# Two-batch transformer block with masked, biased attention and routed expert layers

A Trainium2 kernel in raw Bass, and a series of changes to it. Each change is traced through the code, then its result is given.

The kernel carries two batches of 512 tokens through adapters, normalisation, masked and biased attention, a feed-forward layer and eight gated experts. Attention runs as 32 units (eight head groups of four query tiles), with biases in a six-slot ring and scores in PSUM banks. Twelve of the 14 steps that close batch 0 are spread over the attention loop by `FINISH_AT`, and the last two follow it; those of batch 1 are spread over the first seven of the expert loop's 16 passes. Each expert product splits its weights and its input values into a rounded high part and a rest, made by the scalar engine and by the Pool or vector engine. Each engine follows its own program, and counted semaphores order every hand-over between engines and from loads.

## The inputs

The reference program's inputs, by name, type and shape:

~~~text
x: float32 [2, 512, 128]
itok_B_0_15: int32 [2]
condB_theta: float32 [2]
condB_phi: float32 [2]
itok_B_34_63: int32 [2]
fside_Bx16xSxS_0: float32 [2, 16, 512, 512]
itok_B_6_14: int32 [2]
mask_Bx1xSxS_bk0: bool [2, 1, 512, 512]
L0_cond_down_W: float32 [32, 128]
L0_cond_down_b: float32 [32]
L0_cond_up_W: float32 [128, 32]
L0_cond_up_b: float32 [128]
L0_cond_expert_W: float32 [16, 32, 32]
L0_cond_expert_b: float32 [16, 32]
L0_cond_domain_emb: float32 [16, 32]
L0_cond_ln_gamma: float32 [128]
L0_cond_ln_beta: float32 [128]
L2_cond_W_ada: float32 [128, 256]
L2_cond_b_ada: float32 [256]
L2_cond_Wq: float32 [128, 128]
L2_cond_bq: float32 [128]
L2_cond_Wk: float32 [128, 128]
L2_cond_bk: float32 [128]
L2_cond_Wv: float32 [128, 128]
L2_cond_bv: float32 [128]
L2_cond_Wo: float32 [128, 128]
L2_cond_bo: float32 [128]
L2_cond_W1: float32 [128, 512]
L2_cond_b1: float32 [512]
L2_cond_W2: float32 [512, 128]
L2_cond_b2: float32 [128]
L2_cond_g2: float32 [128]
L2_cond_beta2: float32 [128]
L3_cond_ln_g: float32 [128]
L3_cond_ln_b: float32 [128]
L3_cond_subj_emb: float32 [32, 64]
L3_cond_hyp_w1: float32 [64, 128]
L3_cond_hyp_b1: float32 [128]
L3_cond_hyp_w2: float32 [128, 128]
L3_cond_hyp_b2: float32 [128]
L3_cond_sty_w1: float32 [128, 64]
L3_cond_sty_b1: float32 [64]
L3_cond_sty_w2: float32 [64, 256]
L3_cond_sty_b2: float32 [256]
L3_cond_router_w: float32 [128, 8]
L3_cond_exp_w1: float32 [8, 128, 512]
L3_cond_exp_b1: float32 [8, 512]
L3_cond_exp_w2: float32 [8, 512, 128]
L3_cond_exp_b2: float32 [8, 128]
~~~

## The kernel

This version passes the check below. Parts that the changes do not touch are left out, as marked.

~~~python
import math
from contextlib import ExitStack
import numpy as np
import concourse.bass as bass
from concourse import mybir
from concourse.alu_op_type import AluOpType as ALU
F32 = mybir.dt.float32
BF16 = mybir.dt.bfloat16
F32R = mybir.dt.float32r
I32 = mybir.dt.int32
U8 = mybir.dt.uint8
ACT = mybir.ActivationFunctionType
AX_X = mybir.AxisListType.X
P = 128
B, S, D = 2, 512, 128
TOK = B * S
NT = TOK // P
QT = S // P
A = 32
E0 = 16
NH, DH = 16, 8
HG = 4
NG = B * NH // HG
FF = 512
FT = FF // P
NE = 8
SUBJ, SE = 32, 64
VW = DH + 1
PARTS = 3
PRODUCTS = 8
UNITS = NG * QT
RING = 6
LAG = 5
LN_EPS = 1e-5
MASKED = -1e30
ROUND = 1.5 * 2.0 ** 23
TWO_PI = (6.28125, 0.00193500518798828125, 2 * math.pi - 6.28125 - 0.00193500518798828125)
PI_BELOW = 3.1415925
EARLY = (("ident", P), ("freq", 1), ("iota16", E0), ("row", 1), ("down", A))
LATE = (("w_ada", 2 * D), ("b_ada", 2), ("wq", D), ("wk", D), ("wv", D), ("wo", D), ("bq", 1), ("bk", 1),
        ("g2", 1), ("beta2", 1), ("ln_g", 1), ("ln_b", 1), ("router", NE), ("hyp_w2", D), ("hyp_b1", 1),
        ("hyp_b2", 1), ("sty_w1", D // 2), ("sty_b2", 2), ("b1", FT), ("exp_b1", NE * FT), ("w1", FF), ("w2", FF))
PACK32 = (("expert_w", E0 * A), ("expert_b", E0), ("emb", E0), ("down_b", 1), ("subj", SE), ("eye", A))
PACK64 = (("hyp_w1", D), ("sty_b1", 1), ("sty_w2", 2 * D))
ROWS = (("gamma", D), ("beta", D), ("bv", D), ("bo", D), ("b2", D))
(TURN_CTX0, TURN_CTX1, TURN_BACK, PROJECT, TURN_H, FF1_0, FF1_1, FF1_2, FF1_3, FF2, TURN_H3, ROUTE, TURN_GATES,
 GATED_BIAS) = STEPS = range(14)
FINISH_AT = (43, 45, 47, 49, 52, 54, 56, 58, 60, 62, 65, 67)
FINISH = {at: step for step, at in enumerate(FINISH_AT)}
def width(columns):
    return sum(n for _, n in columns)
def columns_of(tile, columns):
    out, at = {}, 0
    for name, n in columns:
# ... lines 55 to 57 left out
def build(nc, x_t, early_d, late_d, pack32_d, up_d, pack64_d, rows_d, ids_d, ang_d, bias_d, mask_d,
          w1_d, w2_d, eb2_d, out_d):
    with ExitStack() as ctx:
        def sb(name, shape, dt=F32):
            return ctx.enter_context(nc.sbuf_tensor(name, shape, dt))
        def sem(name):
            return ctx.enter_context(nc.semaphore(name))
        def sems(name, n=B):
            return [sem(f"{name}{i}") for i in range(n)]
        bank = [ctx.enter_context(nc.psum_tensor(f"bank{i}", [P, 512], F32)) for i in range(8)]
        score_ps, turned_ps, ctx_ps, aux_ps = bank[0:4], bank[4:6], bank[6], bank[7]
        q_dram = nc.dram_tensor("q_parts", (B, PRODUCTS, D, S), BF16).ap()
        k_dram = nc.dram_tensor("k_parts", (B, PRODUCTS, D, S), BF16).ap()
# ... lines 71 to 118 left out
        with ExitStack() as scope:
            def shared(name, shape, dt=F32):
                return scope.enter_context(nc.sbuf_tensor(name, shape, dt))
# ... lines 122 to 143 left out
        rot_a, rot_b, rot_c = (flat[:, 13312 + 256 * i:13568 + 256 * i].rearrange("p (b d) -> p b d", b=B)
                               for i in range(3))
        swapped = flat[:, 14336:14336 + NT * D].rearrange("p (t d) -> p t d", t=NT)
        def rounded(ap):
            return ap.bitcast(F32R)
        in_xt = sems("in_xt")
        in_early, in_ids, in_angles, in_p32, in_up, in_rows, in_late, in_p64, in_mask, in_eb2 = (
            sem(n) for n in ("in_early", "in_ids", "in_angles", "in_p32", "in_up", "in_rows", "in_late", "in_p64",
                             "in_mask", "in_eb2"))
        bias_in = sems("bias_in", RING)
        experts_in = sems("experts_in", NE)
        stacks_out = sems("stacks_out")
        stack_in = sems("stack_in", NH // HG)
        dve_step, pool_step = sem("dve_step"), sem("pool_step")
# ... lines 158 to 177 left out
                              "ff_half", "ff_ready", "ff2_done", "t_var", "t_rstd", "route_in",
                              "logits_done", "logit_max", "logit_exp", "comb_ready", "comb_turned", "comb_t_ready",
                              "eb2_done", "base_added"))
        gates_hi, gates_ready, h3_hi, h3_ready, y_copied, y_turned, y_added = (
            sems(n) for n in ("gates_hi", "gates_ready", "h3_hi", "h3_ready", "y_copied", "y_turned",
                              "y_added"))
        (eight_ready, w_hi_ready, w_ready, gate_done, gate_copied, up_e_done, hid_gated, hid_hi_ready, hid_ready,
         down_e_done, out_written) = (
            sem(n) for n in ("eight_ready", "w_hi_ready", "w_ready", "gate_done", "gate_copied", "up_e_done",
                             "hid_gated", "hid_hi_ready", "hid_ready", "down_e_done", "out_written"))
        block = ctx.enter_context(nc.Block())
        def wait(eng, semaphore, value):
            if value > 0:
                eng.wait_ge(semaphore, value)
        def chained(eng, semaphore):
            count = [0]
            def link(instruction):
                count[0] += 1
                instruction.then_inc(semaphore, 1)
                eng.wait_ge(semaphore, count[0])
            return link
        def half(b):
            return slice(QT * b, QT * b + QT)
        def tokens(b):
            return slice(S * b, S * b + S)
        def seeded_by_vector(unit, j):
            if j == 2:
                return unit % 2 == 1 if unit < UNITS // B else 2 * unit >= FINISH_AT[TURN_H]
            return j == 0
# ... lines 207 to 218 left out
        def _(sp):
            sp.dma_start(early[:, :], early_d).then_inc(in_early, 16)
            for b in range(B):
                sp.dma_start(xt[:, tokens(b)], x_t[:, tokens(b)]).then_inc(in_xt[b], 16)
            sp.dma_start(up[:, :], up_d).then_inc(in_up, 16)
            sp.dma_start(rows[:, :], rows_d.partition_broadcast(P)).then_inc(in_rows, 16)
            sp.dma_start(late[:, :], late_d).then_inc(in_late, 16)
            sp.dma_start(pack64[:, :], pack64_d).then_inc(in_p64, 16)
            sp.dma_start(mask[:, :, :].rearrange("p (b t) k -> p b t k", b=B),
                         mask_d.rearrange("b (t p) k -> p b t k", p=P)).then_inc(in_mask, 16)
            def load_bias(unit):
                group, tile, slot = unit // QT, unit % QT, unit % RING
                sp.dma_start(ring[:, slot, :, :],
                             bias_d[group, :, tile * P:(tile + 1) * P, :].rearrange("h p k -> p h k")
                             ).then_inc(bias_in[slot], 16)
            def write_parts(b):
                for level, arrived in enumerate((part_hi, part_mid, part_lo)):
                    for kind, dram in enumerate((q_dram, k_dram)):
                        sp.wait_ge(arrived, 2 * b + kind + 1)
                        rows_of = (range(PARTS * level, min(PARTS * level + PARTS, PRODUCTS)) if kind == 0
                                   else range(level, PRODUCTS, PARTS))
                        dest = dram[b, rows_of.start:rows_of.stop:rows_of.step]
                        source = parts[b][:, kind, level:level + 1, :].to_broadcast([P, len(rows_of), S])
                        sp.dma_start(dest.rearrange("r d s -> d r s"), source).then_inc(stacks_out[b], 16)
            def load_stack(group):
                b, g = group // (NH // HG), group % (NH // HG)
# ... lines 245 to 249 left out
            for u in range(RING):
                load_bias(u)
            sp.dma_start(eb2[:, :], eb2_d).then_inc(in_eb2, 16)
            write_parts(0)
            sp.wait_ge(stacks_out[0], 16 * 2 * PARTS)
            load_stack(0)
            load_stack(1)
            write_parts(1)
            load_stack(2)
            load_stack(3)
            sp.wait_ge(stacks_out[1], 16 * 2 * PARTS)
            for u in range(RING, UNITS):
                sp.wait_ge(tr_done, HG * (u - RING + 1))
                load_bias(u)
                group = (u + RING) // QT
                if (u + RING) % QT == 0 and NH // HG <= group < NG:
                    sp.wait_ge(qk_done, HG * QT * (group - NH // HG + 1))
                    load_stack(group)
            sp.wait_ge(pv_done, QT * (NG - 1))
            for e in range(NE):
                sp.dma_start(w_e[:, e, 0, :], w1_d[e]).then_inc(experts_in[e], 16)
                sp.dma_start(w_e[:, e, 1, :].rearrange("p (f d) -> p f d", f=FT),
                             w2_d[e].rearrange("(f p) d -> p f d", p=P)).then_inc(experts_in[e], 16)
            for b in range(B):
                sp.wait_ge(y_added[b], 1)
                sp.dma_start(out_d[b].rearrange("(t p) d -> p t d", p=P), xn[:, half(b), :]).then_inc(out_written, 16)
            sp.wait_ge(out_written, 32)
        @block.gpsimd
        def _(pool):
# ... lines 279 to 282 left out
            pool.wait_ge(ids_ready, 1)
            pool.wait_ge(in_early, 16)
            link(pool.tensor_scalar(trig_x[:, 0:2], trig_x[:, 0:2], C["freq"], 0.0, ALU.mult, ALU.add))
            link(pool.tensor_scalar(trig_k, trig_x, 1 / (2 * math.pi), ROUND, ALU.mult, ALU.add))
# ... lines 287 to 297 left out
            pool.tensor_copy(trig[:, 6:10], trig_k[:, 2:6]).then_inc(trig_ready, 1)
            pool.wait_ge(in_rows, 16)
            pool.wait_ge(sin_done, 1)
            link(pool.tensor_scalar(neg_sin, trig[:, 2:6], -1.0, 0.0, ALU.mult, ALU.add))
# ... lines 302 to 335 left out
            pool.memset(v_all[:, :, :, :, :], 1.0).then_inc(v_pad, 1)
            pool.wait_ge(in_mask, 16)
            pool.tensor_scalar(diag_masked[:, :], ident, MASKED, 0.0, ALU.mult, ALU.add)
            pool.tensor_copy(mask_bf[:, :, :], mask[:, half(1), :]).then_inc(mask_bf_ready, 1)
            def shift(unit, j):
                slot, n = unit % RING, (unit % RING) * HG + j
                pool.wait_ge(sum_done, HG * unit + j + 1)
                pool.tensor_scalar(ring[:, slot, j, :], ring[:, slot, j, :], -1.0, row_max[:, n:n + 1],
                                   ALU.mult, ALU.add).then_inc(shift_done, 1)
            def finish(b, step):
                if step in (PROJECT, FF2):
                    inverse_root(b, 2 if step == PROJECT else 3)
                if step == TURN_H3:
                    pool.wait_ge(t_var[b], 1)
                    pool.tensor_tensor(t_coef[:, 0, b:b + 1], t_coef[:, 0, b:b + 1], minus_half[:, 0:1], ALU.pow
                                       ).then_inc(t_rstd[b], 1)
            for s in range(UNITS + LAG):
                for j in range(HG):
                    if s < UNITS:
                        shift(s, j)
                    if j % 2 and 2 * s + j // 2 - 1 in FINISH:
                        finish(0, FINISH[2 * s + j // 2 - 1])
            def rests(e):
                for layer in range(2):
                    pool.wait_ge(w_hi_ready, 2 * e + layer + 1)
                    pool.tensor_tensor(rounded(w_rest[:, e, layer, :]), w_e[:, e, layer, :], w_hi[:, e, layer, :],
                                       ALU.subtract).then_inc(w_ready, 1)
            rests(0)
            rests(1)
            for c in range(B * NE):
                if c + 2 < NE:
                    rests(c + 2)
                for step in STEPS[2 * c:2 * c + 2]:
                    finish(1, step)
        @block.scalar
        def _(act):
            act.dma_start(ids_i[:, :], ids_d.partition_broadcast(P)).then_inc(in_ids, 16)
            act.dma_start(angles[:, :], ang_d.partition_broadcast(P)).then_inc(in_angles, 16)
            act.dma_start(pack32[:, :], pack32_d).then_inc(in_p32, 16)
            act.wait_ge(in_p32, 16)
            for b in range(B):
                act.wait_ge(down_done, b + 1)
# ... lines 378 to 381 left out
            act.wait_ge(sin_done, 1)
            act.activation(silu_e, trig[:, 0:2], ACT.Exp, scale=-1.0).then_inc(silu_exp_done, 1)
            def root(b, n):
                act.wait_ge(var_ready[b], n + 1)
                act.activation(rstd[:, half(b)], rstd[:, half(b)], ACT.Sqrt).then_inc(rstd_ready[b], 1)
            root(0, 0)
            act.wait_ge(in_late, 16)
            act.wait_ge(in_p64, 16)
            ps = bank[6]
            act.wait_ge(hyp_mm, 1)
            act.activation(seT, ps[0:SE, 0:2], ACT.Copy).then_inc(hyp_in, 1)
            act.wait_ge(hyp_mm, 2)
            act.activation(hid1, ps[:, 2:4], ACT.Relu, bias=L["hyp_b1"]).then_inc(hyp_in, 1)
            act.wait_ge(hyp_mm, 3)
            act.activation(hid2, ps[:, 4:6], ACT.Identity, bias=L["hyp_b2"]).then_inc(hyp_in, 1)
            act.wait_ge(hyp_mm, 4)
            act.activation(hid3, ps[0:SE, 6:8], ACT.Relu, bias=W64["sty_b1"]).then_inc(hyp_in, 1)
            act.wait_ge(hyp_mm, 5)
            act.activation(gam, ps[:, 8:10], ACT.Identity, bias=L["sty_b2"][:, 0:1])
# ... lines 401 to 424 left out
            def seed(unit, j):
                if unit == 0:
                    act.wait_ge(primed, 1)
                    act.wait_ge(in_mask, 16)
                else:
                    act.wait_ge(sum_done, HG * (unit - 1) + j + 1)
                act.activation(score_ps[j][:, :], mask[:, unit // (NG // B * QT) * QT + unit % QT, :], ACT.Copy,
                               scale=MASKED).then_inc(seeded[j], 1)
            def exp(unit, j):
# ... lines 434 to 439 left out
                act.activation(probs[:, group % 2, j, :, qt * P:(qt + 1) * P],
                               turned_ps[j % 2][:, :].rearrange("p (k q) -> p k q", k=QT),
                               ACT.Exp, scale=-1.0).then_inc(exp_done, 1)
            def copy_ctx(group):
                act.wait_ge(pv_done, QT * (group + 1))
                if group >= NG // B:
                    act.wait_ge(ctx_turned[0], 2)
                act.activation(ctx_t[:, group % (NG // B), :], ctx_ps[:, :], ACT.Copy).then_inc(ctx_copied, 1)
            def finish(b, step):
                if step == TURN_BACK:
                    act.wait_ge(ctx_back[b], 1)
                    wait(act, wo_done[0], b)
                    act.activation(ctx_nt[:, :], aux_ps[:, :], ACT.Copy).then_inc(ctx_back_copied[b], 1)
                if step in (TURN_H, TURN_H3):
                    scale, offset = (L["g2"], L["beta2"]) if step == TURN_H else (L["ln_g"], L["ln_b"])
                    act.wait_ge(turned[b], 2 if step == TURN_H else 3)
                    act.activation(h_t[:, :], aux_ps[:, :], ACT.Identity, bias=offset, scale=scale
                                   ).then_inc(affine_done[b], 1)
                if step in (FF1_0, FF1_1, FF1_2, FF1_3):
                    f = step - FF1_0
                    act.wait_ge(ff1_done[b], f + 1)
                    wait(act, ff_ready[b], f - 1)
                    act.activation(ff_g[:, f % 2, :], aux_ps[:, :], ACT.Tanh, bias=b1_tanh[:, f:f + 1], scale=0.851)
                    wait(act, ff2_done[0], b)
                    act.activation(ff_a[:, f, :], aux_ps[:, :], ACT.Identity, bias=b1_half[:, f:f + 1], scale=0.5
                                   ).then_inc(ff_half[b], 1)
                if step == ROUTE:
                    act.wait_ge(route_in[b], 1)
                    act.wait_ge(tr_done, HG * UNITS)
                    act.activation(rounded(h3_parts[:, b, 0, :]), h3_t[:, tokens(b)], ACT.Copy).then_inc(h3_hi[b], 1)
                    act.wait_ge(logit_max[b], 1)
                    act.activation(route[:, 1, half(b), :], route[:, 0, half(b), :], ACT.Exp).then_inc(logit_exp[b], 1)
                if step == TURN_GATES:
                    act.wait_ge(comb_t_ready[b], 1)
                    wait(act, gate_done, NE * b)
                    act.activation(rounded(gates[:, 0, :]), comb_t[:, tokens(b)], ACT.Copy).then_inc(gates_hi[b], 1)
            for j in range(HG):
                if not seeded_by_vector(0, j):
                    seed(0, j)
            for s in range(UNITS + LAG):
                if s % QT == 1 and s >= 2 * QT:
                    copy_ctx(s // QT - 2)
                for j in range(HG):
                    if 1 <= s <= UNITS:
                        exp(s - 1, j)
                    if s + 1 < UNITS and not seeded_by_vector(s + 1, j) and not seeded_by_tensor(s + 1, j):
# ... lines 486 to 488 left out
                if s % QT == 2 and s // QT < NG:
                    group = s // QT
                    wait(act, pv_done, QT * (group - 1))
                    act.wait_ge(v_ready, group // (NG // B) + 1)
                    act.wait_ge(v_pad, 1)
                    act.activation(v_st[:, group % 2, :, :, 0:VW].rearrange("p k h c -> p (k h) c"),
                                   v_all[:, group, :, :, :].rearrange("p k h c -> p (k h) c"),
                                   ACT.Copy).then_inc(v_staged, 1)
            copy_ctx(NG - 1)
            def high_parts(e):
                act.wait_ge(experts_in[e], 32)
                act.wait_ge(pv_done, QT * NG)
                for layer in range(2):
                    act.activation(rounded(w_hi[:, e, layer, :]), w_e[:, e, layer, :], ACT.Copy
                                   ).then_inc(w_hi_ready, 1)
            def copy_gate(c):
                act.wait_ge(gate_done, c + 1)
                wait(act, hid_gated, (c - 1) * FT)
                act.activation(gate[:, c % 2, :], bank[6][:, :], ACT.Copy).then_inc(gate_copied, 1)
            def hidden(c):
                for f in range(FT):
                    act.wait_ge(hid_gated, c * FT + f + 1)
                    act.activation(rounded(hid_hi[:, c % 2, f, :]), hid[:, c % 2, f, :], ACT.Relu
                                   ).then_inc(hid_hi_ready, 1)
            def copy_y(b):
                act.wait_ge(down_e_done, NE * (b + 1))
                wait(act, y_turned[0], b)
                act.activation(y_t[:, :], bank[4 + b][:, :], ACT.Copy).then_inc(y_copied[b], 1)
            high_parts(0)
            high_parts(1)
            for step in STEPS[len(FINISH_AT):]:
                finish(0, step)
            copy_gate(0)
            for c in range(B * NE):
                if c + 2 < NE:
                    high_parts(c + 2)
                if c + 1 < B * NE:
                    copy_gate(c + 1)
                hidden(c)
                if c == NE:
                    copy_y(0)
                for step in STEPS[2 * c:2 * c + 2]:
# ... lines 531 to 533 left out
        def _(pe):
            def turn(b, dest):
                for t in range(QT):
                    last = pe.transpose(dest[:, t * P:(t + 1) * P], zn[:, QT * b + t, :], ident)
                last.then_inc(turned[b], 1)
            pe.wait_ge(in_early, 16)
            for b in range(B):
                pe.wait_ge(in_xt[b], 16)
                pe.matmul(bank[b][0:A, :], C["down"], xt[:, tokens(b)], start=True, stop=True).then_inc(down_done, 1)
            for b in range(B):
                for t in range(QT):
                    at = (QT * b + t) * P
                    pe.matmul(bank[4 + b][:, t * P:(t + 1) * P], xt[:, at:at + P], ident, start=(t == 0), stop=False,
                              skip_group_check=True)
            pe.wait_ge(in_up, 16)
            pe.wait_ge(ones_ready, 1)
            for b in range(B):
# ... lines 551 to 554 left out
                pe.wait_ge(expert_ready, b + 1)
                for t in range(QT):
                    at = (QT * b + t) * P
                    last = pe.matmul(bank[4 + b][:, t * P:(t + 1) * P], ad_e[:, at:at + P], up[:, :],
                                     start=False, stop=(t == QT - 1), skip_group_check=True)
                last.then_inc(up_done, 1)
            pe.wait_ge(in_late, 16)
            pe.wait_ge(silu_ready, 1)
            for i in range(2):
                last = pe.matmul(bank[7][:, 2 * i:2 * i + 2], L["w_ada"][:, i * D:(i + 1) * D], silu,
                                 start=True, stop=True)
            last.then_inc(ada_done, 1)
            pe.wait_ge(in_p32, 16)
            pe.wait_ge(in_p64, 16)
            steps = ((SE, W32["subj"], style_hot[0:SUBJ, :]), (P, W64["hyp_w1"], seT), (P, L["hyp_w2"], hid1),
                     (SE, L["sty_w1"], hid2))
            for i, (m, w, x) in enumerate(steps):
                pe.wait_ge(hyp_in, i + 1)
                pe.matmul(bank[6][0:m, 2 * i:2 * i + 2], w, x, start=True, stop=True).then_inc(hyp_mm, 1)
            pe.wait_ge(hyp_in, 5)
# ... lines 575 to 619 left out
            def values(group, k):
# ... lines 621 to 627 left out
                last.then_inc(pv_done, 1)
            def finish(b, step):
                if step in (TURN_CTX0, TURN_CTX1):
                    part = step - TURN_CTX0
                    pe.wait_ge(ctx_copied, NG // B * (b + 1))
                    wait(pe, ctx_scaled[b], part)
                    wait(pe, base_added[0], b)
                    kept = ident.rearrange("p (h c) -> p h c", c=32)[:, :, 0:VW]
                    for t in range(2):
                        at = (2 * part + t) * P
                        for g in range(NH // HG):
                            to = (t * (NH // HG) + g) * HG * VW
                            last = pe.matmul(aux_ps[:, to:to + HG * VW].rearrange("p (h c) -> p h c", c=VW),
                                             ctx_t[:, g, at:at + P], kept, start=True, stop=True)
                    last.then_inc(ctx_turned[b], 1)
                if step == TURN_BACK:
                    pe.wait_ge(ctx_scaled[b], 2)
                    for t in range(QT):
                        last = pe.transpose(aux_ps[:, t * P:(t + 1) * P], ctx_n[:, t, :], ident)
                    last.then_inc(ctx_back[b], 1)
                if step == PROJECT:
                    pe.wait_ge(ctx_back_copied[b], 1)
                    for t in range(QT):
                        at, dest = (QT * b + t) * P, aux_ps[:, t * P:(t + 1) * P]
                        pe.matmul(dest, xt[:, at:at + P], ident, start=True, stop=False)
                        last = pe.matmul(dest, ctx_nt[:, t * P:(t + 1) * P], L["wo"], start=False, stop=True)
                    last.then_inc(wo_done[b], 1)
                if step in (TURN_H, TURN_H3):
                    pe.wait_ge(norm_ready[b], 3 if step == TURN_H else 4)
                    turn(b, aux_ps)
                if step in (FF1_0, FF1_1, FF1_2, FF1_3):
                    f = step - FF1_0
                    pe.wait_ge(affine_done[b], 2)
                    wait(pe, ff_half[b], f)
                    pe.matmul(aux_ps[:, :], L["w1"][:, f * P:(f + 1) * P], h_t[:, :], start=True, stop=True
                              ).then_inc(ff1_done[b], 1)
                if step == FF2:
                    pe.wait_ge(ff_ready[b], FT)
                    for t in range(QT):
                        for f in range(FT):
                            last = pe.matmul(aux_ps[:, t * P:(t + 1) * P], ff_a[:, f, t * P:(t + 1) * P],
                                             L["w2"][:, f * P:(f + 1) * P], start=(f == 0), stop=(f == FT - 1))
                    last.then_inc(ff2_done[b], 1)
                if step == ROUTE:
                    pe.wait_ge(route_in[b], 1)
                    for t in range(QT):
                        last = pe.matmul(aux_ps[:, t * NE:(t + 1) * NE], h3_t[:, (QT * b + t) * P:(QT * b + t + 1) * P],
                                         L["router"], start=True, stop=True)
                    last.then_inc(logits_done[b], 1)
                if step == TURN_GATES:
                    pe.wait_ge(comb_ready[b], 1)
                    for t in range(QT):
                        last = pe.transpose(aux_ps[0:NE, t * P:(t + 1) * P], route[:, 11, QT * b + t, :], ident)
                    last.then_inc(comb_turned[b], 1)
                if step == GATED_BIAS:
                    pe.wait_ge(comb_t_ready[b], 1)
                    pe.wait_ge(in_eb2, 16)
                    for t in range(QT):
                        last = pe.matmul(aux_ps[:, t * P:(t + 1) * P], comb_t[:, (QT * b + t) * P:(QT * b + t + 1) * P],
                                         eb2[:, :], start=True, stop=True)
                    last.then_inc(eb2_done[b], 1)
# ... lines 689 to 702 left out
            def product(out, w, w_rest, x, x_rest, first, last):
                pe.matmul(out, rounded(w), rounded(x), start=first, stop=False)
                pe.matmul(out, rounded(w_rest), rounded(x), start=False, stop=False)
                return pe.matmul(out, rounded(w), rounded(x_rest), start=False, stop=last)
            def spread_gates(c):
                b, e = c // NE, c % NE
                pe.wait_ge(gates_ready[b], 1)
                pe.wait_ge(eight_ready, 1)
                wait(pe, gate_copied, c)
                row = rounded(eight[:, e:e + 1]).to_broadcast([NE, P])
                pe.matmul(bank[6][:, :], row, rounded(gates[:, 0, :]), start=True, stop=False)
                pe.matmul(bank[6][:, :], row, rounded(gates[:, 1, :]), start=False, stop=True).then_inc(gate_done, 1)
            def layer1(c):
                b, e = c // NE, c % NE
                pe.wait_ge(h3_ready[b], 1)
                pe.wait_ge(w_ready, 2 * e + 1)
                if c == 0:
                    pe.wait_ge(sum_done, HG * UNITS)
                for f in range(FT):
                    wait(pe, hid_gated, (c - 1) * FT + f + 1)
                    cols = slice(f * P, (f + 1) * P)
                    product(bank[f][:, :], w_hi[:, e, 0, cols], w_rest[:, e, 0, cols], h3_parts[:, b, 0, :],
                            h3_parts[:, b, 1, :], True, True).then_inc(up_e_done, 1)
            def layer2(c):
                b, e = c // NE, c % NE
                pe.wait_ge(w_ready, 2 * e + 2)
                for f in range(FT):
                    pe.wait_ge(hid_ready, c * FT + f + 1)
                    cols = slice(f * P, (f + 1) * P)
                    last = product(bank[4 + b][:, :], w_hi[:, e, 1, cols], w_rest[:, e, 1, cols], hid_hi[:, c % 2, f, :],
                                   hid_rest[:, c % 2, f, :], e == 0 and f == 0, e == NE - 1 and f == FT - 1)
                last.then_inc(down_e_done, 1)
            def turn_out(b):
                pe.wait_ge(y_copied[b], 1)
                for t in range(QT):
                    last = pe.transpose(bank[4 + b][:, t * P:(t + 1) * P], y_t[:, t * P:(t + 1) * P], ident)
                last.then_inc(y_turned[b], 1)
            layer1(0)
            finish(0, TURN_GATES)
            spread_gates(0)
            finish(0, GATED_BIAS)
            pe.wait_ge(exp_done, HG * UNITS)
            for c in range(B * NE):
                if c + 1 < B * NE:
                    spread_gates(c + 1)
                    layer1(c + 1)
                if c == NE:
                    turn_out(0)
                for step in STEPS[2 * c:2 * c + 1]:
                    finish(1, step)
                layer2(c)
                for step in STEPS[2 * c + 1:2 * c + 2]:
                    finish(1, step)
            turn_out(1)
        @block.vector
        def _(dve):
            link = chained(dve, dve_step)
            dve.wait_ge(in_ids, 16)
            link(dve.tensor_copy(id_f, ids_i[:, :]))
            dve.tensor_scalar(trig_x[:, 0:2], id_f[:, 2:4], 0.01, 4000.0, ALU.mult, ALU.mult)
            dve.wait_ge(in_angles, 16)
            dve.tensor_copy(trig_x[:, 2:6], angles[:, :]).then_inc(ids_ready, 1)
            link(dve.tensor_scalar(dom, id_f[:, 0:2], 0.0, float(E0 - 1), ALU.max, ALU.min))
            link(dve.tensor_tensor(valid, dom, id_f[:, 0:2], ALU.is_equal))
            dve.wait_ge(in_early, 16)
            dve.wait_ge(in_p32, 16)
            for b in range(B):
                link(dve.tensor_scalar(hot[:, b, :], C["iota16"][0:A, :], dom[0:A, b:b + 1], None, ALU.is_equal))
# ... lines 771 to 785 left out
            link(dve.tensor_scalar(style_cmp, style_cmp, 0.0, float(SUBJ - 1), ALU.max, ALU.min))
            dve.tensor_scalar(style_hot, style_cmp, C["row"], None, ALU.is_equal).then_inc(hyp_in, 1)
            def expert_out(b):
                dve.wait_ge(expert_done, b + 1)
                dve.tensor_scalar(ad_e[0:A, tokens(b)], bank[2 + b][0:A, :], emb_b[:, 2 * b:2 * b + 1],
                                  None, ALU.add).then_inc(expert_ready, 1)
            def moments_of(b, source=xn[:, :, :], first=0):
                for t in range(QT * b, QT * b + QT):
# ... lines 794 to 809 left out
            def tiles_of(ps):
                return ps[:, :].rearrange("p (t d) -> p t d", t=QT)
# ... lines 812 to 874 left out
            def seed(unit, j):
                if unit == 0:
                    dve.wait_ge(primed, 1)
                    dve.wait_ge(in_mask, 16)
                else:
                    dve.wait_ge(sum_done, HG * (unit - 1) + j + 1)
                dve.tensor_scalar(score_ps[j][:, :], mask[:, unit // (NG // B * QT) * QT + unit % QT, :], MASKED, None,
                                  ALU.mult).then_inc(seeded[j], 1)
            def add_bias(unit, j):
                slot, n = unit % RING, (unit % RING) * HG + j
                if j == 0:
                    dve.wait_ge(bias_in[slot], 16 * (unit // RING + 1))
                dve.wait_ge(qk_done, HG * unit + j + 1)
                dve.tensor_tensor_reduce(ring[:, slot, j, :], score_ps[j][:, :], ring[:, slot, j, :], 1.0,
                                         -3.0e38, ALU.add, ALU.max, row_max[:, n:n + 1]).then_inc(sum_done, 1)
# ... lines 890 to 896 left out
            def top_two(b):
# ... lines 898 to 918 left out
                dve.tensor_tensor(rt(b, 11), rt(b, 10), per_token(tok(b, 6)), ALU.mult).then_inc(comb_ready[b], 1)
            def finish(b, step):
                residual = xn[:, half(b), :]
                if step in (TURN_CTX0, TURN_CTX1):
                    part = step - TURN_CTX0
                    dve.wait_ge(ctx_turned[b], part + 1)
                    t0 = 2 * part
                    context = aux_ps[:, 0:2 * NH * VW].rearrange("p (h c) -> p h c", c=VW)
                    r = ctx_r[:, :, :].rearrange("p t h -> p (t h)")
                    link(dve.reciprocal(r, context[:, :, DH]))
                    link(dve.tensor_tensor(ctx_r[:, :, :], ctx_r[:, :, :],
                                           all_masked[:, 2, QT * b + t0:QT * b + t0 + 2].unsqueeze(2)
                                           .to_broadcast([P, 2, NH]), ALU.add))
                    link(dve.tensor_tensor(ctx_n[:, t0:t0 + 2, :].rearrange("p t (h c) -> p (t h) c", c=DH),
                                           context[:, :, 0:DH], r.unsqueeze(2).to_broadcast([P, 2 * NH, DH]),
                                           ALU.mult))
                    dve.tensor_copy(small[:, 54:55], ctx_r[:, 0, 0:1]).then_inc(ctx_scaled[b], 1)
                if step == PROJECT:
                    dve.wait_ge(wo_done[b], 1)
                    link(dve.tensor_tensor(residual, tiles_of(aux_ps), R["bo"].unsqueeze(1).to_broadcast([P, QT, D]),
                                           ALU.add))
                    moments_of(b, first=QT * b)
                if step == FF2:
                    dve.wait_ge(ff2_done[b], 1)
                    link(dve.tensor_tensor(residual, tiles_of(aux_ps), residual, ALU.add))
                    moments_of(b, first=QT * b)
                if step == ROUTE:
                    dve.wait_ge(logits_done[b], 1)
                    link(dve.tensor_reduce(tok(b, 0), logits, AX_X, ALU.max))
                    dve.tensor_tensor(rt(b, 0), logits, per_token(tok(b, 0)), ALU.subtract).then_inc(logit_max[b], 1)
                if step == TURN_GATES:
                    dve.wait_ge(comb_turned[b], 1)
                    dve.tensor_copy(comb_t[:, tokens(b)], aux_ps[0:NE, :]).then_inc(comb_t_ready[b], 1)
                if step == GATED_BIAS:
                    dve.wait_ge(eb2_done[b], 1)
                    dve.tensor_tensor(residual, tiles_of(aux_ps), residual, ALU.add).then_inc(base_added[b], 1)
            def settle(b, step):
                if step == PROJECT:
                    normalise(b, 2)
                if step in (FF1_0, FF1_1, FF1_2, FF1_3):
                    f = step - FF1_0
                    dve.wait_ge(ff_half[b], f + 1)
                    dve.scalar_tensor_tensor(ff_a[:, f, :], ff_g[:, f % 2, :], 1.0, ff_a[:, f, :],
                                             ALU.add, ALU.mult).then_inc(ff_ready[b], 1)
                if step == FF1_0:
                    dve.wait_ge(norm_ready[b], 3)
                    link(dve.tensor_tensor(xn[:, half(b), :], xn[:, half(b), :],
                                           R["b2"].unsqueeze(1).to_broadcast([P, QT, D]), ALU.add))
                if step == FF2:
                    normalise(b, 3)
                if step == TURN_H3:
                    dve.wait_ge(affine_done[b], 3)
                    link(dve.bn_stats(t_stats[:, b, :], h_t[:, :]))
                    link(dve.bn_aggr(t_mom[:, b, :], t_stats[:, b, :]))
                    dve.tensor_scalar(t_coef[:, 0, b:b + 1], t_mom[:, b, 1:2], 1e-8, None, ALU.add
                                      ).then_inc(t_var[b], 1)
                    dve.wait_ge(t_rstd[b], 1)
                    link(dve.tensor_tensor(t_coef[:, 1, b:b + 1], t_coef[:, 0, b:b + 1], gam[:, b:b + 1], ALU.mult))
                    link(dve.tensor_tensor(t_coef[:, 2, b:b + 1], t_coef[:, 1, b:b + 1], t_mom[:, b, 0:1], ALU.mult))
                    link(dve.tensor_tensor(t_coef[:, 3, b:b + 1], bet[:, b:b + 1], t_coef[:, 2, b:b + 1],
                                           ALU.subtract))
                    dve.tensor_scalar(h3_t[:, tokens(b)], h_t[:, :], t_coef[:, 1, b:b + 1], t_coef[:, 3, b:b + 1],
                                      ALU.mult, ALU.add).then_inc(route_in[b], 1)
                if step == ROUTE:
                    dve.wait_ge(h3_hi[b], 1)
                    dve.tensor_tensor(rounded(h3_parts[:, b, 1, :]), h3_t[:, tokens(b)], h3_parts[:, b, 0, :],
                                      ALU.subtract).then_inc(h3_ready[b], 1)
                    top_two(b)
                if step == TURN_GATES:
                    dve.wait_ge(gates_hi[b], 1)
                    dve.tensor_tensor(rounded(gates[:, 1, :]), comb_t[:, tokens(b)], gates[:, 0, :], ALU.subtract
                                      ).then_inc(gates_ready[b], 1)
            seed(0, 0)
            for s in range(UNITS + LAG):
                for j in range(HG):
                    if s < UNITS:
                        add_bias(s, j)
                        if j % 2 and s + 1 < UNITS and seeded_by_vector(s + 1, j - 1):
                            seed(s + 1, j - 1)
                    if j % 2 and 2 * s + j // 2 - 1 in FINISH:
                        finish(0, FINISH[2 * s + j // 2 - 1])
                    if j % 2 and 2 * s + j // 2 - 2 in FINISH:
                        settle(0, FINISH[2 * s + j // 2 - 2])
                if s == NT + 1:
                    dve.tensor_copy(rounded(eight[:, :]), ident[0:NE, 0:NE]).then_inc(eight_ready, 1)
                if s < NT:
                    link(dve.tensor_reduce(all_masked[:, 0, s:s + 1], mask[:, s, :], AX_X, ALU.min))
                if s == NT:
                    link(dve.tensor_scalar(all_masked[:, 1, :], all_masked[:, 0, :], -1.0, 1.0, ALU.mult, ALU.add))
                    link(dve.reciprocal(all_masked[:, 2, :], all_masked[:, 1, :]))
                    link(dve.tensor_scalar(all_masked[:, 2, :], all_masked[:, 2, :], 0.0, None, ALU.mult))
                    dve.wait_ge(softplus_done, 1)
                    link(dve.tensor_scalar(gam, gam, 0.0, 1e-8, ALU.max, ALU.add))
                    link(dve.tensor_tensor(gam, gam, soft_l, ALU.add))
            for step in STEPS[len(FINISH_AT):]:
                finish(0, step)
                settle(0, step)
            def gated(c, f):
                dve.wait_ge(up_e_done, c * FT + f + 1)
                if f == 0:
                    dve.wait_ge(gate_copied, c + 1)
                    wait(dve, down_e_done, c - 1)
                dve.scalar_tensor_tensor(hid[:, c % 2, f, :], bank[f][:, :],
                                         L["exp_b1"][:, (c % NE) * FT + f:(c % NE) * FT + f + 1],
                                         gate[:, c % 2, :], ALU.add, ALU.mult).then_inc(hid_gated, 1)
            def rest(c, f):
                dve.wait_ge(hid_hi_ready, c * FT + f + 1)
                dve.scalar_tensor_tensor(rounded(hid_rest[:, c % 2, f, :]), hid[:, c % 2, f, :], 0.0,
                                         hid_hi[:, c % 2, f, :], ALU.max, ALU.subtract).then_inc(hid_ready, 1)
            def add_y(b):
                dve.wait_ge(base_added[b], 1)
                dve.wait_ge(y_turned[b], 1)
                dve.tensor_tensor(xn[:, half(b), :], tiles_of(bank[4 + b]), xn[:, half(b), :], ALU.add
                                  ).then_inc(y_added[b], 1)
            for c in range(B * NE):
                gated(c, 0)
                for f in range(1, FT):
                    gated(c, f)
                    rest(c, f - 1)
                rest(c, FT - 1)
                if c == NE:
                    add_y(0)
                for step in STEPS[2 * c:2 * c + 2]:
                    finish(1, step)
                    settle(1, step)
            add_y(1)
def kernel(**inputs):
    import concourse.bacc as bacc
    from concourse.bass_utils import run_bass_kernel_spmd
# ... lines 1048 to 1063 left out
    early = pack(EARLY, {
        "ident": np.eye(P, dtype=f32), "freq": np.concatenate([freq, freq])[:, None],
        "iota16": np.tile(np.arange(E0, dtype=f32), (P, 1)), "row": np.arange(P, dtype=f32)[:, None],
# ... lines 1067 to 1094 left out
    args = [nc.dram_tensor(f"in_{n}", a.shape, mybir.dt.from_np(a.dtype), kind="ExternalInput").ap()
            for n, a in arrays.items()]
    args.append(nc.dram_tensor("out", (B, S, D), F32, kind="ExternalOutput").ap())
# ... lines 1098 to 1101 left out
~~~

## The check

Each version is built for the chip and then run in the instruction-level simulator with its race detector on. The run must end, and the outputs must be finite and agree with the reference within bounds. A version can fail by a data race (a PSUM bank conflict among them), a semaphore race, a deadlock, NaN or inf, wrong values, a read of memory that it has not written, or a refusal by the build. The simulator fills memory that was never written with NaN and refuses most reads of bytes that still belong to an earlier tile.

## Change 1, to the kernel above

~~~diff
--- before.py
+++ after.py
@@ -515,13 +515,12 @@
                 wait(act, y_turned[0], b)
                 act.activation(y_t[:, :], bank[4 + b][:, :], ACT.Copy).then_inc(y_copied[b], 1)
             high_parts(0)
-            high_parts(1)
             for step in STEPS[len(FINISH_AT):]:
                 finish(0, step)
             copy_gate(0)
             for c in range(B * NE):
-                if c + 2 < NE:
-                    high_parts(c + 2)
+                if c + 1 < NE:
+                    high_parts(c + 1)
                 if c + 1 < B * NE:
                     copy_gate(c + 1)
                 hidden(c)
~~~

The change makes the scalar engine run `high_parts` one expert ahead of the expert loop instead of two, while the Pool engine still runs `rests` two ahead. Two things are to be checked: whether `w_ready` reaches each count `layer1` and `layer2` wait for, and whether `w_hi_ready` can reach each count `rests` waits for before the scalar engine needs anything from the Pool engine's later `finish(1, step)`.

`rests(e)` adds two to `w_ready`, so eight calls give 16, the largest count `layer2` asks for with `2 * e + 2`. Each addition first needs `w_hi_ready` at `2 * e + layer + 1`. Through expert 6 this works: `high_parts(6)` opens the scalar engine's pass c = 5 and frees `rests(6)`, which stands in the Pool engine's pass c = 4.

`high_parts(7)` now opens scalar pass c = 6, while `rests(7)` stands in Pool pass c = 5. `TURN_H3` and `ROUTE`, steps 10 and 11, belong to pass 5. Seven calls of `high_parts` leave `w_hi_ready` at 14, and `rests(7)` waits for 15 ahead of the Pool engine's `finish(1, step)`.

So `t_rstd[1]` is never raised. The vector engine stops at `dve.wait_ge(t_rstd[b], 1)`, and `route_in[1]` stays 0. The scalar engine's `ROUTE` step stops at `act.wait_ge(route_in[b], 1)`, one pass short of `high_parts(7)`, which the Pool engine needs. The circle is closed, and the tensor engine's `ROUTE` waits on the same count.

Verdict: it deadlocks.

Result: the version deadlocked.

~~~text
DeadlockException: Deadlock detected!
simulate(): machine quiescent with 36 timeline(s) still parked — deadlock:
  core 0 I-1247: parked on SemWait { wait: SyncWait { sync_type: semaphore, id: 212, ant_name: Some("route_in1"), wait_mode: sem_ge_imm, wait_value: Some(1), wait_reg: None }, receive_overhead_ns: 4 }
  core 0 I-199: parked on SemWait { wait: SyncWait { sync_type: semaphore, id: 241, ant_name: Some("y_added0"), wait_mode: sem_ge_imm, wait_value: Some(1), wait_reg: None }, receive_overhead_ns: 0 }
  core 0 I-3088: parked on DeviceAcquire { device: Engine { engine: PE, component: WAIT_STAGE }, role: OTHER, parts: DeviceParts { mask: 65535, mode: 0 } }
[cut]
~~~

## Change 2, to the kernel above

~~~diff
--- before.py
+++ after.py
@@ -565,7 +565,6 @@
                                  start=True, stop=True)
             last.then_inc(ada_done, 1)
             pe.wait_ge(in_p32, 16)
-            pe.wait_ge(in_p64, 16)
             steps = ((SE, W32["subj"], style_hot[0:SUBJ, :]), (P, W64["hyp_w1"], seT), (P, L["hyp_w2"], hid1),
                      (SE, L["sty_w1"], hid2))
             for i, (m, w, x) in enumerate(steps):
~~~

The change removes the tensor engine's own wait on `in_p64` ahead of the small chain of matmuls in `steps`. Two things are to be checked: whether every tensor-engine read of `pack64`, from `W64["hyp_w1"]` on, is ordered after its load by the `hyp_in` waits, and whether the first matmul of `steps`, which waits only for `hyp_in` at 1, reads nothing that the load of `pack64` writes.

The second matmul of `steps` reads `W64["hyp_w1"]` and waits for `hyp_in` at 2. The vector engine raises `hyp_in` once, with `style_hot`; the scalar engine's first four raises are for `seT`, `hid1`, `hid2` and `hid3`. The scalar engine's first raise needs `hyp_mm` at 1, hence the first matmul, hence the vector engine's raise. Count 2 therefore means that `seT` has been written. Ahead of `seT` stands `act.wait_ge(in_p64, 16)`, and the Trainium skill ("DMA: Bandwidth & Descriptors") states that the full 16 means all data has landed. The read of `W64["hyp_w1"]` is ordered through that chain, and so is whatever follows `pe.wait_ge(hyp_in, 5)`, since 5 includes 2.

The first matmul takes `W32["subj"]` and `style_hot[0:SUBJ, :]`. `W32` is `pack32`, covered by the kept `pe.wait_ge(in_p32, 16)`, and `style_hot` is what `hyp_in` at 1 announces. The third and fourth weights, `L["hyp_w2"]` and `L["sty_w1"]`, lie in `late`, behind `pe.wait_ge(in_late, 16)`. No printed tensor-engine read of `pack64` precedes its load.

Verdict: it passes the check.

Result: the version passed the check.

## Change 3, on top of change 2

~~~diff
--- before.py
+++ after.py
@@ -45,7 +45,8 @@
 ROWS = (("gamma", D), ("beta", D), ("bv", D), ("bo", D), ("b2", D))
 (TURN_CTX0, TURN_CTX1, TURN_BACK, PROJECT, TURN_H, FF1_0, FF1_1, FF1_2, FF1_3, FF2, TURN_H3, ROUTE, TURN_GATES,
  GATED_BIAS) = STEPS = range(14)
-FINISH_AT = (43, 45, 47, 49, 52, 54, 56, 58, 60, 62, 65, 67)
+FINISH_AT = (43, 45, 47, 49, 53, 56, 58, 60, 62, 64, 67, 69)
+POOL_RESTS = (2, 3)
 FINISH = {at: step for step, at in enumerate(FINISH_AT)}
 def width(columns):
     return sum(n for _, n in columns)
@@ -181,10 +182,11 @@
         gates_hi, gates_ready, h3_hi, h3_ready, y_copied, y_turned, y_added = (
             sems(n) for n in ("gates_hi", "gates_ready", "h3_hi", "h3_ready", "y_copied", "y_turned",
                               "y_added"))
-        (eight_ready, w_hi_ready, w_ready, gate_done, gate_copied, up_e_done, hid_gated, hid_hi_ready, hid_ready,
+        hid_ready, pool_hid_ready = sem("hid_ready"), sem("pool_hid_ready")
+        (hid_relu, eight_ready, w_hi_ready, w_ready, gate_done, gate_copied, up_e_done, hid_gated, hid_hi_ready,
          down_e_done, out_written) = (
-            sem(n) for n in ("eight_ready", "w_hi_ready", "w_ready", "gate_done", "gate_copied", "up_e_done",
-                             "hid_gated", "hid_hi_ready", "hid_ready", "down_e_done", "out_written"))
+            sem(n) for n in ("hid_relu", "eight_ready", "w_hi_ready", "w_ready", "gate_done", "gate_copied", "up_e_done",
+                             "hid_gated", "hid_hi_ready", "down_e_done", "out_written"))
         block = ctx.enter_context(nc.Block())
         def wait(eng, semaphore, value):
             if value > 0:
@@ -223,7 +225,7 @@
             sp.dma_start(up[:, :], up_d).then_inc(in_up, 16)
             sp.dma_start(rows[:, :], rows_d.partition_broadcast(P)).then_inc(in_rows, 16)
             sp.dma_start(late[:, :], late_d).then_inc(in_late, 16)
-            sp.dma_start(pack64[:, :], pack64_d).then_inc(in_p64, 16)
+            sp.dma_start(pack64[:, :], pack64_d).then_inc(in_late, 16)
             sp.dma_start(mask[:, :, :].rearrange("p (b t) k -> p b t k", b=B),
                          mask_d.rearrange("b (t p) k -> p b t k", p=P)).then_inc(in_mask, 16)
             def load_bias(unit):
@@ -363,6 +365,10 @@
             rests(0)
             rests(1)
             for c in range(B * NE):
+                for f in POOL_RESTS:
+                    pool.wait_ge(hid_hi_ready, c * FT + f + 1)
+                    pool.tensor_tensor(rounded(hid_rest[:, c % 2, f, :]), hid[:, c % 2, f, :],
+                                       hid_hi[:, c % 2, f, :], ALU.subtract).then_inc(pool_hid_ready, 1)
                 if c + 2 < NE:
                     rests(c + 2)
                 for step in STEPS[2 * c:2 * c + 2]:
@@ -385,8 +391,7 @@
                 act.wait_ge(var_ready[b], n + 1)
                 act.activation(rstd[:, half(b)], rstd[:, half(b)], ACT.Sqrt).then_inc(rstd_ready[b], 1)
             root(0, 0)
-            act.wait_ge(in_late, 16)
-            act.wait_ge(in_p64, 16)
+            act.wait_ge(in_late, 32)
             ps = bank[6]
             act.wait_ge(hyp_mm, 1)
             act.activation(seT, ps[0:SE, 0:2], ACT.Copy).then_inc(hyp_in, 1)
@@ -508,6 +513,9 @@
             def hidden(c):
                 for f in range(FT):
                     act.wait_ge(hid_gated, c * FT + f + 1)
+                    if f in POOL_RESTS:
+                        act.activation(hid[:, c % 2, f, :], hid[:, c % 2, f, :], ACT.Relu).then_inc(hid_relu, 1)
+                        act.wait_ge(hid_relu, c * len(POOL_RESTS) + POOL_RESTS.index(f) + 1)
                     act.activation(rounded(hid_hi[:, c % 2, f, :]), hid[:, c % 2, f, :], ACT.Relu
                                    ).then_inc(hid_hi_ready, 1)
             def copy_y(b):
@@ -558,7 +566,7 @@
                     last = pe.matmul(bank[4 + b][:, t * P:(t + 1) * P], ad_e[:, at:at + P], up[:, :],
                                      start=False, stop=(t == QT - 1), skip_group_check=True)
                 last.then_inc(up_done, 1)
-            pe.wait_ge(in_late, 16)
+            pe.wait_ge(in_late, 32)
             pe.wait_ge(silu_ready, 1)
             for i in range(2):
                 last = pe.matmul(bank[7][:, 2 * i:2 * i + 2], L["w_ada"][:, i * D:(i + 1) * D], silu,
@@ -726,7 +734,10 @@
                 b, e = c // NE, c % NE
                 pe.wait_ge(w_ready, 2 * e + 2)
                 for f in range(FT):
-                    pe.wait_ge(hid_ready, c * FT + f + 1)
+                    if f in POOL_RESTS:
+                        pe.wait_ge(pool_hid_ready, c * len(POOL_RESTS) + POOL_RESTS.index(f) + 1)
+                    else:
+                        pe.wait_ge(hid_ready, c * (FT - len(POOL_RESTS)) + f + 1)
                     cols = slice(f * P, (f + 1) * P)
                     last = product(bank[4 + b][:, :], w_hi[:, e, 1, cols], w_rest[:, e, 1, cols], hid_hi[:, c % 2, f, :],
                                    hid_rest[:, c % 2, f, :], e == 0 and f == 0, e == NE - 1 and f == FT - 1)
@@ -741,10 +752,14 @@
             spread_gates(0)
             finish(0, GATED_BIAS)
             pe.wait_ge(exp_done, HG * UNITS)
+            spread_gates(1)
             for c in range(B * NE):
+                if c + 1 == NE:
+                    spread_gates(NE)
                 if c + 1 < B * NE:
-                    spread_gates(c + 1)
                     layer1(c + 1)
+                if c + 2 < B * NE and c + 2 != NE:
+                    spread_gates(c + 2)
                 if c == NE:
                     turn_out(0)
                 for step in STEPS[2 * c:2 * c + 1]:
@@ -1029,15 +1044,21 @@
                 dve.wait_ge(y_turned[b], 1)
                 dve.tensor_tensor(xn[:, half(b), :], tiles_of(bank[4 + b]), xn[:, half(b), :], ALU.add
                                   ).then_inc(y_added[b], 1)
+            for f in range(FT):
+                gated(0, f)
             for c in range(B * NE):
-                gated(c, 0)
-                for f in range(1, FT):
-                    gated(c, f)
-                    rest(c, f - 1)
-                rest(c, FT - 1)
+                for f in range(FT):
+                    if f not in POOL_RESTS:
+                        rest(c, f)
                 if c == NE:
                     add_y(0)
-                for step in STEPS[2 * c:2 * c + 2]:
+                for step in STEPS[2 * c:2 * c + 1]:
+                    finish(1, step)
+                    settle(1, step)
+                if c + 1 < B * NE:
+                    for f in range(FT):
+                        gated(c + 1, f)
+                for step in STEPS[2 * c + 1:2 * c + 2]:
                     finish(1, step)
                     settle(1, step)
             add_y(1)
~~~

The change gives half of the `hid_rest` subtractions to the Pool engine, counts the `pack64` load on `in_late`, moves `FINISH_AT`, and reorders `spread_gates` and `gated`. Two things are to be checked: whether each `hid_rest` tile is taken from rectified `hid` and complete before `layer2` reads it, and whether the reordered waits on `gate_copied`, `gates_ready` and `up_e_done` can all be met.

For f = 2 and 3 the scalar engine rectifies `hid` in place, waits for its own `hid_relu`, writes `hid_hi`, then raises `hid_hi_ready`. The Pool engine waits for `c * FT + f + 1` of that, so it subtracts from rectified values. `pool_hid_ready` grows by two per pass, and `layer2` waits for 2c + 1 and 2c + 2; `hid_ready` also grows by two, with the same counts for f = 0 and 1. `gated(c + 2, 0)` rewrites the slot only at `down_e_done` c + 1, after `layer2(c)`.

In pass c, `spread_gates(c + 2)` needs `gate_copied` c + 2, from `copy_gate(c + 1)`, whose gate was spread one pass earlier, before the loop for c = 0, or at the top of the same pass for c = 7. `gated(c + 1, f)` follows `layer1(c + 1)`, which needs `gated(c, f)`, the `rests` of its expert, which the Pool engine runs before its pass c, and for batch 1 the `h3_ready[1]` of the vector engine's pass 5. The Pool engine's new waits ahead of `rests(c + 2)` need `hidden(c)`, which follows `gated(c, f)`. `spread_gates(NE)` waits until pass 7, after `TURN_GATES` of pass 6 has led to `gates_ready[1]`. Every wait is met by earlier work.

`FINISH_AT` keeps gaps of at least two, so each vector `settle` precedes the next `finish`, and its last position, 69, lies below the 72 that the Pool and vector loops reach. The two loads on `in_late` total the 32 awaited.

Verdict: it passes the check.

Result: the version passed the check.
